# A change to a kernel

A Trainium2 kernel in raw Bass. Each change is traced through the code before it is run; then its result is given, and at the end why.

## The inputs

From the reference program:

~~~python
kernel_name = 'mk_conv_preact_d1_conv_nchw32_8ffce0'
~~~

The reference program's inputs, by name, type and shape:

~~~text
x: float32 [4, 32, 384, 196]
L0_conv_fc1_w: float32 [1536, 384]
L0_conv_fc1_b: float32 [1536]
L0_conv_fc1_gamma: float32 [1536]
L0_conv_fc1_beta: float32 [1536]
L0_conv_fc2_w: float32 [384, 1536]
L0_conv_fc2_b: float32 [384]
L0_conv_fc2_gamma: float32 [384]
L0_conv_fc2_beta: float32 [384]
~~~

## The kernel

This version passes the check below. Parts that the changes do not touch are left out, as marked.

~~~python
from contextlib import ExitStack
import concourse.bass as bass
from concourse import mybir
F32 = mybir.dt.float32
F16 = mybir.dt.float16
F8 = mybir.dt.float8e4
I32 = mybir.dt.int32
ALU = mybir.AluOpType
ACT = mybir.ActivationFunctionType
AX = mybir.AxisListType
T, B, C, H, N = 4, 32, 384, 1536, 196
P = 128
PAIR = 2
G = B // PAIR
PN = PAIR * N
TN = T * PN
KC = C // P
HC = H // P
HP = HC // 2
TAU = 1.5
EPS = 1e-5
KEEP = 1.0 - 1.0 / TAU
XRING = 4
SPIKE_RING = 3
STAGES = 4
UNITS = 6
W_AFTER = (2, 5)
RESIDS = 3
LAST = G - 3
EARLY = LAST - 4
def pair_of(s):
    return (s + G - XRING) % G
ENDS = G - LAST
JOBS = [(s, m) for s in range(LAST) for m in range(HC)]
JOBS += [(s, m) for s in range(LAST, G) for m in range(4)]
JOBS += [(s, m) for m in range(4, HC) for s in range(LAST, G)]
END_JOBS = ENDS * HC
JOB = {sm: j for j, sm in enumerate(JOBS)}
FINAL = [max(i for i in range(END_JOBS) if JOBS[LAST * HC + i][1] // 2 == q) for q in range(HP)]
UNIT_LOADS = {7: 0, 9: 1, 13: 2, 16: 3, 19: 4, 22: 5, 25: 6, 28: 7, 31: 8, 34: 9}
def spiking_mlp(nc, x, fc1_w, fc1_b, fc1_gamma, fc1_beta, fc2_w, fc2_b, fc2_gamma, fc2_beta, out):
    with ExitStack() as ctx:
        def sb(name, shape, dt):
            return ctx.enter_context(nc.sbuf_tensor(name, shape, dt))
        def sem(name):
            return ctx.enter_context(nc.semaphore(name))
        ctx.enter_context(nc.allow_non_contiguous_dma(reason="per-channel parameters, a few KB"))
        w2_hi = sb("w2_hi", [P, HC, C], F16)
        w2_lo = sb("w2_lo", [P, HC, C], F16)
        ident = sb("ident", [P, P], F32)
        ones = sb("ones", [P, P], F32)
        affine1 = sb("affine1", [P, G, 2 * T * KC], F32)
        par1 = sb("par1", [P, 3, HC], F32)
        par2 = sb("par2", [P, 3, KC], F32)
        scale1 = sb("scale1", [P, 2, HC], F32)
        fixed = sb("fixed", [P, 4, HC], F32)
        scale2 = sb("scale2", [P, 2, KC], F32)
        affine2 = sb("affine2", [P, 2, HC], F32)
        tiny = sb("tiny", [P, 12, HC], F32)
        h_moments = sb("h_moments", [P, HC, 2], F32)
        XT = T * KC * PN
        x_mem = sb("x_mem", [P, XRING * XT], F32)
        x_ring = x_mem[:, :].rearrange("p (r t b k n) -> p r t b k n", r=XRING, t=T, b=PAIR, k=KC)
        hid = x_mem[:, :].rearrange("p (u m n) -> p u m n", u=UNITS, m=2)
        SPIKES = KC * TN // 4
        WORDS = 2 * KC * H // 2 + HC * G * T * 6 + SPIKE_RING * SPIKES + STAGES * TN + KC * PN
# ... lines 67 to 88 left out
        w1_nat = mem[:, o:o + HC * C].rearrange("p (m c) -> p m c", m=HC)
        o += HC * C
        w2_nat = mem[:, o:o + KC * H].rearrange("p (k h) -> p k h", k=KC)
# ... lines 92 to 94 left out
        NS = G * T * KC
        stats = spikes2_mem[:, 0:6 * NS]
        mu, m2, tmp_a, tmp_b = (spikes2_mem[:, (6 + i) * NS:(7 + i) * NS] for i in range(4))
        gn_mean, gn_var, gn_rstd, gn_tmp, gn_shift = (
            spikes2_mem[:, 10 * NS + i * G * T:10 * NS + (i + 1) * G * T] for i in range(5))
        h_spill = nc.dram_tensor("h_spill", (G, HC, P, TN), F32, kind="Internal").ap()
        psum = ctx.enter_context(nc.psum_tensor("psum", [P, 8, 512], F32))
        halves = psum[:, :, :].rearrange("p (f t) n -> p f t n", f=2)[:, :, :, 0:PN]
        by_sample = psum[:, :, :].rearrange("p (f t) (b n) -> p f (t b) n", f=2, b=PAIR)[:, :, :, 0:N]
        GN_BANK = 7
        w_loaded = [sem("w1_loaded"), sem("w2_loaded")]
        par1_loaded = sem("par1_loaded")
        par2_loaded = sem("par2_loaded")
        consts_set = sem("consts_set")
# ... lines 109 to 113 left out
        x_loaded = [[sem(f"x_loaded{r}_{t}") for t in range(T)] for r in range(XRING)]
        x_free = sem("x_free")
        dve_step = sem("dve_step")
        gn_sums = sem("gn_sums")
        gn_squared = sem("gn_squared")
        root_in = sem("root_in")
        root_out = sem("root_out")
        affine_part = sem("affine_part")
        affine1_ready = sem("affine1_ready")
        y_act = sem("y_act")
        lif1_step = sem("lif1_step")
# ... lines 125 to 140 left out
        resid_added = [[sem(f"resid_added{r}_{t}") for t in range(T)] for r in range(RESIDS)]
        resid_biased = sem("resid_biased")
        stored = [sem(f"stored{r}") for r in range(RESIDS)]
        def dram(a, t, g):
            return a[t, g * PAIR:(g + 1) * PAIR, :, :].rearrange("b (p k) n -> p b (k n)", k=KC)
        block = ctx.enter_context(nc.Block())
        @block.sync
        def _(sp):
            def load_tile(g, r):
                for t in range(T):
                    sp.dma_start(x_ring[:, r, t, :, :, :].rearrange("p b k n -> p b (k n)"), dram(x, t, g)
                                 ).then_inc(x_loaded[r][t], 16)
            for g in range(G):
                if g >= XRING:
                    sp.wait_ge(x_free, g - XRING + 1)
                load_tile(g, g % XRING)
                if g == W_AFTER[0]:
                    sp.dma_start(w1_nat, fc1_w.rearrange("(m p) c -> p m c", p=P)).then_inc(w_loaded[0], 16)
                if g == W_AFTER[1]:
                    sp.dma_start(w2_nat, fc2_w.rearrange("(p k) h -> p k h", k=KC)).then_inc(w_loaded[1], 16)
            def reload(s):
                if s < G:
                    sp.wait_ge(spikes1_ready, s - XRING + 1)
                    load_tile(pair_of(s), s % XRING)
            def store_hidden(j):
                s, m = JOBS[j]
                sp.wait_ge(g1_read, j + 1)
                sp.dma_start(h_spill[s, m, :, :], stage[:, j % STAGES, :]).then_inc(h_stored[j % STAGES], 16)
            def load_hidden(u):
                n, q = u // HP, u % HP
                if n >= G:
                    return
                for s, m in ((n, 2 * q), (n, 2 * q + 1)):
                    j = JOB[s, m]
                    sp.wait_ge(h_stored[j % STAGES], 16 * (j // STAGES + 1))
                if u < UNITS:
                    sp.wait_ge(spikes1_ready, G)
                else:
                    sp.wait_ge(spikes2_ready, u - UNITS + 1)
                sp.dma_start(hid[:, u % UNITS, :, :], h_spill[n, 2 * q:2 * q + 2, :, :].rearrange("m p n -> p m n")
                             ).then_inc(h_loaded[u % UNITS], 16)
            def load_resid(n):
                sp.wait_ge(stored[n % RESIDS], 16 * T * (n // RESIDS))
                for t in range(T):
                    sp.dma_start(resid[:, n % RESIDS, t * PAIR:(t + 1) * PAIR, :, :].rearrange("p b k n -> p b (k n)"),
                                 dram(x, t, pair_of(n))).then_inc(resid_loaded[n % RESIDS], 16)
            def store_result(n, t):
                sp.dma_start(dram(out, t, pair_of(n)),
                             resid[:, n % RESIDS, t * PAIR:(t + 1) * PAIR, :, :].rearrange("p b k n -> p b (k n)")
                             ).then_inc(stored[n % RESIDS], 16)
            for i, v in enumerate((fc1_b, fc1_gamma, fc1_beta)):
                sp.dma_start(par1[:, i, :], v.rearrange("(m p) -> p m", p=P)).then_inc(par1_loaded, 16)
            reload(XRING)
            for s in range(LAST):
                for m in range(HC):
                    store_hidden(JOB[s, m])
                    if m == 8:
                        reload(s + 1 + XRING)
            for i in range(END_JOBS):
                store_hidden(LAST * HC + i)
                if i in UNIT_LOADS:
                    load_hidden(UNIT_LOADS[i])
            sp.wait_ge(affine2_ready, HP)
            for r in range(STAGES):
                sp.wait_ge(h_stored[r], 16 * len(JOBS) // STAGES)
            load_hidden(UNITS + 4)
            load_hidden(UNITS + 5)
            for n in range(1, G):
# ... lines 209 to 212 left out
                for t in range(T):
                    sp.wait_ge(resid_added[(n - 1) % RESIDS][t], 16 * ((n - 1) // RESIDS + 1))
                    store_result(n - 1, t)
                load_hidden((n + 1) * HP + 4)
# ... lines 217 to 225 left out
        def _(act):
            for i, v in enumerate((fc2_b, fc2_gamma, fc2_beta)):
                act.dma_start(par2[:, i, :], v.rearrange("(p k) -> p k", k=KC)).then_inc(par2_loaded, 16)
            act.wait_ge(w_scales, 1)
            for m in range(HC):
                act.activation(w1_nat[:, m, :], w1_nat[:, m, :], ACT.Copy, scale=scale1[:, 0, m:m + 1]
                               ).then_inc(w_scaled, 1)
            act.wait_ge(w_scales, 2)
            for k in range(KC):
                act.activation(w2_nat[:, k, :], w2_nat[:, k, :], ACT.Copy, scale=scale2[:, 0, k:k + 1]
                               ).then_inc(w_scaled, 1)
            for q in range(9 + HC):
                act.wait_ge(w_transposed, q + 1)
                if q >= 4:
                    act.wait_ge(w_lo_set, q - 3)
                if q < 9:
                    cols, high = 512, w1_hi[:, q // 3, (q % 3) * 512:(q % 3 + 1) * 512]
                else:
                    cols, high = C, w2_hi[:, q - 9, :]
                act.activation(w_turned[:, q % 4, 0:cols], psum[:, q % 4, 0:cols], ACT.Copy).then_inc(w_hi_set, 1)
                act.activation(high, psum[:, q % 4, 0:cols], ACT.Copy).then_inc(w_hi_set, 1)
            def root(n, dst, src):
                act.wait_ge(root_in, n + 1)
                act.activation(dst, src, ACT.Sqrt).then_inc(root_out, 1)
            root(0, gn_rstd, gn_var)
            root(1, tiny[:, 3, 0:KC], tiny[:, 2, 0:KC])
            def normalise(s, e):
                t, k = e // KC, e % KC
                r, g = s % XRING, pair_of(s)
                act.wait_ge(x_loaded[r][t], 16 * (G // XRING + s // XRING))
                act.activation(x_ring[:, r, t, :, k, :], x_ring[:, r, t, :, k, :], ACT.Identity,
                               scale=affine1[:, g, e:e + 1], bias=affine1[:, g, T * KC + e:T * KC + e + 1]
                               ).then_inc(y_act, 1)
            def keep_hidden(j):
                act.wait_ge(g1_done, j + 1)
                if j >= STAGES:
                    act.wait_ge(h_counted, j - STAGES + 1)
                    act.wait_ge(h_stored[j % STAGES], 16 * (j // STAGES))
                act.activation(stage[:, j % STAGES, :].rearrange("p (t n) -> p t n", t=T), halves[:, j % 2, :, :], ACT.Copy
                               ).then_inc(g1_read, 1)
            def scale_hidden(u, i):
                n, m = u // HP, 2 * (u % HP) + i
                act.wait_ge(affine2_ready, u + 1 if n == 0 else HP)
                act.wait_ge(h_loaded[u % UNITS], 16 * (u // UNITS + 1))
                act.activation(hid[:, u % UNITS, i, :], hid[:, u % UNITS, i, :], ACT.Identity,
                               scale=affine2[:, 0, m:m + 1], bias=affine2[:, 1, m:m + 1]).then_inc(h_scaled, 1)
            act.wait_ge(affine1_ready, 1)
            for s in range(2):
                for e in range(T * KC):
                    normalise(s, e)
# ... lines 276 to 281 left out
                        normalise(s + 2, 2 * m)
                        normalise(s + 2, 2 * m + 1)
            def affine2_root(q):
                root(2 + q, tiny[:, 3, 2 * q:2 * q + 2], tiny[:, 2, 2 * q:2 * q + 2])
            for i in range(END_JOBS):
                keep_hidden(LAST * HC + i)
                if i < T * KC // 2:
# ... lines 289 to 300 left out
            def result(n, k):
                e = n * KC + k
                act.wait_ge(g2_done, e + 1)
                if k == 0 and n >= RESIDS:
                    act.wait_ge(stored[n % RESIDS], 16 * T * (n // RESIDS))
                act.activation(resid[:, n % RESIDS, :, k, :], by_sample[:, e % 2, :, :], ACT.Identity,
                               scale=scale2[:, 1, k:k + 1], bias=par2[:, 0, k:k + 1]).then_inc(g2_read, 1)
            for r in range(STAGES):
                act.wait_ge(h_stored[r], 16 * len(JOBS) // STAGES)
            act.wait_ge(affine2_ready, HP)
            for n in range(G - 1):
                for k in range(KC):
# ... lines 313 to 317 left out
                result(n, KC - 1)
            act.wait_ge(resid_loaded[(G - 1) % RESIDS], 16 * T)
            for k in range(KC):
                v = resid[:, (G - 1) % RESIDS, :, k, :]
                act.activation(v, v, ACT.Identity, scale=1.0, bias=par2[:, 0, k:k + 1]).then_inc(resid_biased, 1)
        @block.vector
        def _(dve):
            count = [0]
            def link(ins):
                count[0] += 1
                ins.then_inc(dve_step, 1)
                dve.wait_ge(dve_step, count[0])
            def weight_scales(n, w, sc, rows):
                dve.wait_ge(w_loaded[n], 16)
                big = tiny[:, 0, 0:rows]
                link(dve.tensor_reduce(big, w, AX.X, ALU.max, apply_absolute_value=True))
                link(dve.tensor_scalar(big, big, 2.0 ** -100, None, ALU.max))
                expo = tiny[:, 1, 0:rows].bitcast(I32)
                link(dve.tensor_scalar(expo, big.bitcast(I32), 0x7F800000, None, ALU.bitwise_and))
                link(dve.tensor_scalar(sc[:, 0, :].bitcast(I32), expo, -1.0, float(268 << 23), ALU.mult, ALU.add))
                link(dve.tensor_scalar(sc[:, 1, :].bitcast(I32), expo, float(-(14 << 23)), None, ALU.add))
                dve.sem_inc(w_scales, 1)
            for g in range(G):
                r = g % XRING
                for t in range(T):
                    dve.wait_ge(x_loaded[r][t], 16 * (g // XRING + 1))
                    for k in range(KC):
                        e = (g * T + t) * KC + k
                        ins = dve.bn_stats(stats[:, 6 * e:6 * e + 6], x_ring[:, r, t, :, k, :])
                ins.then_inc(x_free, 1)
                if g == W_AFTER[0] + 2:
                    weight_scales(0, w1_nat, scale1, HC)
                if g == W_AFTER[1] + 2:
                    weight_scales(1, w2_nat, scale2, KC)
            dve.wait_ge(x_free, G)
            st = stats.rearrange("p (s v) -> p v s", v=6)
            link(dve.tensor_tensor(mu, st[:, 1, :], st[:, 4, :], ALU.add))
            link(dve.tensor_scalar(mu, mu, 0.5, None, ALU.mult))
            dve.sem_inc(gn_sums, 1)
            link(dve.tensor_tensor(tmp_a, st[:, 1, :], st[:, 4, :], ALU.subtract))
            link(dve.tensor_tensor(tmp_a, tmp_a, tmp_a, ALU.mult))
            link(dve.tensor_tensor(m2, st[:, 2, :], st[:, 5, :], ALU.add))
            link(dve.scalar_tensor_tensor(out=m2, in0=tmp_a, scalar=PN / 4.0, in1=m2, op0=ALU.mult, op1=ALU.add))
            link(dve.tensor_scalar(m2, m2, 1.0 / PN, None, ALU.mult))
            def by_chunk(v):
                return v.rearrange("p (s k) -> p s k", k=KC)
            def over_chunks(v):
                return v.unsqueeze(2).to_broadcast([P, G * T, KC])
            def over_slots(v):
                return v.unsqueeze(1).to_broadcast([P, G * T, KC])
            def newton_rsqrt(dst, var, tmp, n):
                dve.wait_ge(root_out, n)
                link(dve.reciprocal(dst, dst))
                link(dve.scalar_tensor_tensor(out=tmp, in0=dst, scalar=-0.5, in1=dst, op0=ALU.mult, op1=ALU.mult))
                link(dve.tensor_tensor(tmp, tmp, var, ALU.mult))
                link(dve.scalar_tensor_tensor(out=dst, in0=tmp, scalar=1.5, in1=dst, op0=ALU.add, op1=ALU.mult))
            sums = psum[:, GN_BANK, 0:G * T]
            dve.wait_ge(gn_sums, 2)
            link(dve.tensor_scalar(gn_mean, sums, 1.0 / C, None, ALU.mult))
            link(dve.tensor_tensor(by_chunk(mu), by_chunk(mu), over_chunks(gn_mean), ALU.subtract))
            link(dve.tensor_tensor(tmp_a, mu, mu, ALU.mult))
            link(dve.tensor_tensor(tmp_a, tmp_a, m2, ALU.add))
            dve.sem_inc(gn_sums, 1)
            dve.wait_ge(gn_sums, 4)
            link(dve.tensor_scalar(gn_var, sums, 1.0 / C, EPS, ALU.mult, ALU.add))
            dve.sem_inc(root_in, 1)
            newton_rsqrt(gn_rstd, gn_var, gn_tmp, 1)
            link(dve.tensor_tensor(by_chunk(mu), by_chunk(mu), over_chunks(gn_rstd), ALU.mult))
            bn_mean, bn_var, bn_rstd, bn_tmp, bn_scale = (tiny[:, i, 0:KC] for i in (1, 2, 3, 4, 5))
            link(dve.tensor_reduce(bn_mean, mu.rearrange("p (s k) -> p k s", k=KC), AX.X, ALU.add))
            link(dve.tensor_scalar(bn_mean, bn_mean, 1.0 / (G * T), None, ALU.mult))
            dve.tensor_tensor(gn_tmp, gn_rstd, gn_rstd, ALU.mult).then_inc(gn_squared, 1)
            link(dve.tensor_tensor(by_chunk(tmp_a), by_chunk(mu), over_slots(bn_mean), ALU.subtract))
            dve.wait_ge(gn_squared, 1)
            link(dve.tensor_tensor(by_chunk(tmp_b), by_chunk(m2), over_chunks(gn_tmp), ALU.mult))
            link(dve.tensor_tensor(tmp_a, tmp_a, tmp_a, ALU.mult))
            link(dve.tensor_tensor(tmp_a, tmp_a, tmp_b, ALU.add))
            link(dve.tensor_reduce(bn_var, tmp_a.rearrange("p (s k) -> p k s", k=KC), AX.X, ALU.add))
            link(dve.tensor_scalar(bn_var, bn_var, 1.0 / (G * T), EPS, ALU.mult, ALU.add))
            dve.sem_inc(root_in, 1)
            newton_rsqrt(bn_rstd, bn_var, bn_tmp, 2)
            dve.wait_ge(par2_loaded, 48)
            dve.scalar_tensor_tensor(out=gn_shift, in0=gn_mean, scalar=-1.0, in1=gn_rstd,
                                     op0=ALU.mult, op1=ALU.mult).then_inc(affine_part, 1)
            dve.tensor_tensor(bn_scale, par2[:, 1, :], bn_rstd, ALU.mult).then_inc(affine_part, 1)
            dve.wait_ge(affine_part, 2)
            biases = [affine1[:, :, T * KC + k:2 * T * KC:KC] for k in range(KC)]
            for k, b in enumerate(biases):
                dve.tensor_scalar(b, gn_shift.rearrange("p (g t) -> p g t", g=G), bn_mean[:, k:k + 1],
                                  bn_scale[:, k:k + 1], ALU.subtract, ALU.mult).then_inc(affine_part, 1)
            for k in range(KC):
                dve.tensor_scalar(affine1[:, :, k:T * KC:KC], gn_rstd.rearrange("p (g t) -> p g t", g=G),
                                  bn_scale[:, k:k + 1], 1.0 / TAU, ALU.mult, ALU.mult).then_inc(affine_part, 1)
            dve.wait_ge(affine_part, 2 + KC)
            for k, b in enumerate(biases):
                dve.tensor_scalar(b, b, par2[:, 2, k:k + 1], 1.0 / TAU, ALU.add, ALU.mult).then_inc(affine_part, 1)
            dve.wait_ge(affine_part, 2 + 3 * KC)
            dve.sem_inc(affine1_ready, 1)
            inv = scale1[:, 1, :]
            bias, gamma, beta = par1[:, 0, :], par1[:, 1, :], par1[:, 2, :]
            inv_squared, gain, inv_gain, offset = (fixed[:, i, :] for i in range(4))
            HALF = KC * N
            LIF1_OPS = 2 * PAIR * (T - 1)
            def lif1(s, i):
                r = s % XRING
                t, b = i // (2 * PAIR), i % PAIR
                here = x_ring[:, r, t, b, :, :].rearrange("p k n -> p (k n)")
                after = x_ring[:, r, t + 1, b, :, :].rearrange("p k n -> p (k n)")
                state = lif1_state[:, b * HALF:(b + 1) * HALF]
                if i >= 2:
                    dve.wait_ge(lif1_step, s * LIF1_OPS + i - 1)
                if i % (2 * PAIR) < PAIR:
                    if t == 0:
                        dve.wait_ge(y_act, (s * T + 1) * KC)
                    ins = dve.scalar_tensor_tensor(out=state, in0=here, scalar=1.0, in1=here,
                                                   op0=ALU.is_lt, op1=ALU.mult)
                else:
                    dve.wait_ge(y_act, (s * T + t + 2) * KC)
                    ins = dve.scalar_tensor_tensor(out=after, in0=state, scalar=KEEP, in1=after,
                                                   op0=ALU.mult, op1=ALU.add)
                ins.then_inc(lif1_step, 1)
            def fire1(s):
                if s >= SPIKE_RING:
                    dve.wait_ge(g1_done, (s - SPIKE_RING + 1) * HC)
                dve.wait_ge(lif1_step, (s + 1) * LIF1_OPS)
                dve.tensor_scalar(spikes1[:, s % SPIKE_RING, :, :].rearrange("p k (u n) -> p u k n", n=N),
                                  x_ring[:, s % XRING, :, :, :, :].rearrange("p t b k n -> p (t b) k n"),
                                  1.0, None, ALU.is_ge, saturate=False).then_inc(spikes1_ready, 1)
            def count_hidden(j):
                s, m = JOBS[j]
                dve.wait_ge(g1_read, j + 1)
                for t in range(T):
                    ins = dve.bn_stats(h_stats[:, m, s * T + t, :], stage[:, j % STAGES, t * PN:(t + 1) * PN])
                ins.then_inc(h_counted, 1)
            dve.wait_ge(w_lo_set, 9 + HC)
            for i in range(LIF1_OPS):
                lif1(0, i)
            fire1(0)
            dve.wait_ge(par1_loaded, 48)
            link(dve.tensor_tensor(inv_squared, inv, inv, ALU.mult))
            link(dve.tensor_scalar(gain, gamma, 1.0 / TAU, None, ALU.mult))
            link(dve.tensor_tensor(inv_gain, gain, inv, ALU.mult))
            link(dve.tensor_scalar(offset, beta, 1.0 / TAU, None, ALU.mult))
            def gather_early(m):
                late = h_triplets[:, m, 8 * EARLY - 1, :]
                link(dve.bn_aggr(h_moments[:, m, :], h_triplets[:, m, 0:8 * EARLY, :].rearrange("p s v -> p (s v)")))
                dve.memset(late[:, 0:1], float(EARLY * TN)).then_inc(early_part, 1)
                dve.tensor_copy(late[:, 1:2], h_moments[:, m, 0:1]).then_inc(early_part, 1)
                dve.tensor_scalar(late[:, 2:3], h_moments[:, m, 1:2], float(EARLY * TN), None, ALU.mult
                                  ).then_inc(early_part, 1)
            for s in range(LAST - 1):
                for m in range(HC):
                    count_hidden(JOB[s, m])
                    if s >= EARLY and m % 3 == 2:
                        if s == EARLY and m == 2:
                            dve.wait_ge(h_counted, EARLY * HC)
                        gather_early((s - EARLY) * 4 + m // 3)
                    if m < LIF1_OPS // 2:
# ... lines 476 to 509 left out
            def fire2(u, c):
                n, q = u // HP, u % HP
                dve.wait_ge(lif2_step[c], chain_ops[c])
                if n == 1 and q == 0:
                    dve.wait_ge(g1_done, len(JOBS))
                if n >= 2 and q == 0:
                    dve.wait_ge(g2_done, (n - 1) * KC)
                dve.tensor_scalar(spikes2[n % 2][:, 2 * q:2 * q + 2, :], hid[:, u % UNITS, :, :], 1.0, None, ALU.is_ge,
                                  saturate=False).then_inc(spikes2_ready, 1)
            t2, t3, t4, t5, t6 = (tiny[:, i, :] for i in (2, 3, 4, 5, 6))
            def moments(q):
                at = slice(2 * q, 2 * q + 2)
                for m in range(2 * q, 2 * q + 2):
                    link(dve.bn_aggr(h_moments[:, m, :], h_triplets[:, m, 8 * EARLY - 1:, :].rearrange("p s v -> p (s v)")))
                link(dve.tensor_tensor(t2[:, at], h_moments[:, at, 1], inv_squared[:, at], ALU.mult))
                link(dve.tensor_scalar(t2[:, at], t2[:, at], EPS, None, ALU.add))
                dve.sem_inc(root_in, 1)
                link(dve.tensor_tensor(t5[:, at], h_moments[:, at, 0], inv[:, at], ALU.mult))
                link(dve.tensor_tensor(t5[:, at], t5[:, at], bias[:, at], ALU.add))
                link(dve.tensor_tensor(t5[:, at], bias[:, at], t5[:, at], ALU.subtract))
            def set_affine2(q):
                at = slice(2 * q, 2 * q + 2)
                newton_rsqrt(t3[:, at], t2[:, at], t4[:, at], 3 + q)
                link(dve.tensor_tensor(affine2[:, 0, at], t3[:, at], inv_gain[:, at], ALU.mult))
                link(dve.tensor_tensor(t6[:, at], t3[:, at], gain[:, at], ALU.mult))
                link(dve.tensor_tensor(t5[:, at], t5[:, at], t6[:, at], ALU.mult))
                link(dve.tensor_tensor(affine2[:, 1, at], t5[:, at], offset[:, at], ALU.add))
                dve.sem_inc(affine2_ready, 1)
# ... lines 538 to 561 left out
            def result(n, k):
                e = n * KC + k
                dve.wait_ge(g2_done, e + 1)
                dve.wait_ge(resid_biased, k + 1)
                dve.scalar_tensor_tensor(out=resid[:, n % RESIDS, :, k, :], in0=by_sample[:, e % 2, :, :],
                                         scalar=scale2[:, 1, k:k + 1], in1=resid[:, n % RESIDS, :, k, :],
                                         op0=ALU.mult, op1=ALU.add).then_inc(g2_read, 1)
# ... lines 569 to 581 left out
            for t in range(T):
                at_t = slice(t * PAIR, (t + 1) * PAIR)
                dve.wait_ge(final_done, t + 1)
                dve.scalar_tensor_tensor(out=resid[:, n % RESIDS, at_t, k, :], in0=by_sample[:, half, at_t, :],
                                         scalar=scale2[:, 1, k:k + 1], in1=resid[:, n % RESIDS, at_t, k, :],
                                         op0=ALU.mult, op1=ALU.add).then_inc(final_read, 1)
        @block.gpsimd
        def _(pool):
            pool.memset(ones[:, :], 1.0).then_inc(consts_set, 1)
            pool.memset(ident[:, :], 0.0).then_inc(consts_set, 1)
            pool.wait_ge(consts_set, 2)
            pool.affine_select(out=ident[:, :], in_=ident[:, :], compare_op=ALU.not_equal, fill=1.0, base=0,
                               pattern=[[-1, P]], channel_multiplier=1).then_inc(consts_set, 1)
            for q in range(9 + HC):
                pool.wait_ge(w_hi_set, 2 * (q + 1))
                if q < 9:
                    cols, at_w = 512, (slice(None), q // 3, slice((q % 3) * 512, (q % 3 + 1) * 512))
                    high, low = w1_hi[at_w], w1_lo[at_w]
                else:
                    cols, high, low = C, w2_hi[:, q - 9, :], w2_lo[:, q - 9, :]
                pool.tensor_tensor(low, w_turned[:, q % 4, 0:cols], high, ALU.subtract).then_inc(w_lo_set, 1)
            for n in range(G - 1):
                pool.wait_ge(g2_read, (n + 1) * KC)
                for t in range(T):
                    pool.dma_start(resid[:, n % RESIDS, t * PAIR:(t + 1) * PAIR, :, :].rearrange("p b k n -> p b (k n)"),
                                   dram(x, t, pair_of(n)), accum_op=ALU.add).then_inc(resid_added[n % RESIDS][t], 16)
        @block.tensor
        def _(pe):
            pe.wait_ge(consts_set, 3)
            for q in range(9 + HC):
                if q >= 4:
                    pe.wait_ge(w_hi_set, 2 * (q - 3))
                if q < 9:
                    pe.wait_ge(w_scaled, 4 * (q % 3 + 1))
                    for i in range(4):
                        ins = pe.transpose(psum[:, q % 4, i * P:(i + 1) * P],
                                           w1_nat[:, 4 * (q % 3) + i, q // 3:C:KC], ident[:, :])
                else:
                    pe.wait_ge(w_scaled, HC + KC)
                    m = q - 9
                    for k in range(KC):
                        ins = pe.transpose(psum[:, q % 4, k * P:(k + 1) * P], w2_nat[:, k, m * P:(m + 1) * P],
                                           ident[:, :])
                ins.then_inc(w_transposed, 1)
            for n, v in enumerate((mu, tmp_a)):
                pe.wait_ge(gn_sums, 2 * n + 1)
                for k in range(KC):
                    ins = pe.matmul(psum[:, GN_BANK, 0:G * T], ones[:, :], v.rearrange("p (s k) -> p k s", k=KC)[:, k, :],
                                    start=(k == 0), stop=(k == KC - 1))
                ins.then_inc(gn_sums, 1)
            pe.wait_ge(w_hi_set, 2 * (9 + HC))
            pe.wait_ge(w_lo_set, 9 + HC)
            for j, (s, m) in enumerate(JOBS):
                if m == 0 or s >= LAST:
                    pe.wait_ge(spikes1_ready, s + 1)
                if j >= 2:
                    pe.wait_ge(g1_read, j - 1)
                n = 0
                for w in (w1_hi, w1_lo):
                    for k in range(KC):
# ... lines 642 to 645 left out
                        n += 1
                ins.then_inc(g1_done, 1)
            def second_product(n, k, q0, q1, times=range(T)):
                e = n * KC + k
# ... lines 650 to 673 left out
_INS = ["x", "L0_conv_fc1_w", "L0_conv_fc1_b", "L0_conv_fc1_gamma", "L0_conv_fc1_beta",
        "L0_conv_fc2_w", "L0_conv_fc2_b", "L0_conv_fc2_gamma", "L0_conv_fc2_beta"]
def kernel(**inputs):
# ... lines 677 to 681 left out
    for name in _INS:
        a = np.ascontiguousarray(inputs[name])
        arrays[f"in_{name}"] = a
        args.append(nc.dram_tensor(f"in_{name}", a.shape, mybir.dt.from_np(a.dtype), kind="ExternalInput").ap())
    args.append(nc.dram_tensor("out_0", (T, B, C, N), F32, kind="ExternalOutput").ap())
# ... lines 687 to 690 left out
~~~

## The check

Each version is built for the chip and then run in the instruction-level simulator with its race detector on. The run must end, and the outputs must be finite and agree with the reference within bounds. A version can fail by a data race, a semaphore race, a deadlock, NaN or inf, wrong values, a read of memory that it has not written, or a refusal by the build. The simulator fills memory that was never written with NaN and refuses most reads of bytes that still belong to an earlier tile. The race detector takes semaphore waits and drains, with what follows from them, as order. Queue order serves between TensorE's matmuls and transposes, except in the row-tile case below; on another engine it does not order a compute instruction's write after an earlier compute instruction's read, whatever the distance. It also counts as data races, when nothing orders them, two engines on one PSUM bank and 32-partition quadrant, reads included; two matmuls from different row tiles of one tiling mode into one bank and quadrant; and two Pool instructions in which different Q7 cores both read or both write the same 16 partitions, the cores being counted from each operand's start partition. A wait on an engine's compute instruction covers its earlier compute instructions. Most reads of SBUF or PSUM bytes last written under another tensor's name are refused, padding included.

## Change 1, to the kernel above

~~~diff
--- before.py
+++ after.py
@@ -24,7 +24,9 @@
 SPIKE_RING = 3
 STAGES = 4
 UNITS = 6
-W_AFTER = (2, 5)
+W_PARTS = {(2, t): (0, t) for t in range(4)}
+W_PARTS.update({(5, t): (1, t) for t in range(KC)})
+W1_PART = HC // 4
 RESIDS = 3
 LAST = G - 3
 EARLY = LAST - 4
@@ -49,11 +51,13 @@
         w2_lo = sb("w2_lo", [P, HC, C], F16)
         ident = sb("ident", [P, P], F32)
         ones = sb("ones", [P, P], F32)
+        eps = sb("eps", [P, 1], F32)
         affine1 = sb("affine1", [P, G, 2 * T * KC], F32)
         par1 = sb("par1", [P, 3, HC], F32)
         par2 = sb("par2", [P, 3, KC], F32)
         scale1 = sb("scale1", [P, 2, HC], F32)
         fixed = sb("fixed", [P, 4, HC], F32)
+        beta1 = sb("beta1", [P, KC], F32)[:, :]
         scale2 = sb("scale2", [P, 2, KC], F32)
         affine2 = sb("affine2", [P, 2, HC], F32)
         tiny = sb("tiny", [P, 12, HC], F32)
@@ -101,8 +105,9 @@
         psum = ctx.enter_context(nc.psum_tensor("psum", [P, 8, 512], F32))
         halves = psum[:, :, :].rearrange("p (f t) n -> p f t n", f=2)[:, :, :, 0:PN]
         by_sample = psum[:, :, :].rearrange("p (f t) (b n) -> p f (t b) n", f=2, b=PAIR)[:, :, :, 0:N]
-        GN_BANK = 7
-        w_loaded = [sem("w1_loaded"), sem("w2_loaded")]
+        GN_BANK = 6
+        w_loaded = [[sem(f"w1_loaded{i}") for i in range(4)], [sem(f"w2_loaded{i}") for i in range(KC)]]
+        w_peaks = sem("w_peaks")
         par1_loaded = sem("par1_loaded")
         par2_loaded = sem("par2_loaded")
         consts_set = sem("consts_set")
@@ -115,10 +120,10 @@
         x_free = sem("x_free")
         dve_step = sem("dve_step")
         gn_sums = sem("gn_sums")
-        gn_squared = sem("gn_squared")
+        bn_sums = sem("bn_sums")
+        var_out = sem("var_out")
         root_in = sem("root_in")
         root_out = sem("root_out")
-        affine_part = sem("affine_part")
         affine1_ready = sem("affine1_ready")
         y_act = sem("y_act")
         lif1_step = sem("lif1_step")
@@ -141,23 +146,31 @@
         resid_added = [[sem(f"resid_added{r}_{t}") for t in range(T)] for r in range(RESIDS)]
         resid_biased = sem("resid_biased")
         stored = [sem(f"stored{r}") for r in range(RESIDS)]
+        def w_part(n, i):
+            if n == 0:
+                rows = slice(i * W1_PART, (i + 1) * W1_PART)
+                return w1_nat[:, rows, :], fc1_w.rearrange("(m p) c -> p m c", p=P)[:, rows, :], rows
+            return w2_nat[:, i:i + 1, :], fc2_w.rearrange("(p k) h -> p k h", k=KC)[:, i:i + 1, :], slice(i, i + 1)
         def dram(a, t, g):
             return a[t, g * PAIR:(g + 1) * PAIR, :, :].rearrange("b (p k) n -> p b (k n)", k=KC)
         block = ctx.enter_context(nc.Block())
         @block.sync
         def _(sp):
+            def load_piece(g, r, t):
+                sp.dma_start(x_ring[:, r, t, :, :, :].rearrange("p b k n -> p b (k n)"), dram(x, t, g)
+                             ).then_inc(x_loaded[r][t], 16)
             def load_tile(g, r):
                 for t in range(T):
-                    sp.dma_start(x_ring[:, r, t, :, :, :].rearrange("p b k n -> p b (k n)"), dram(x, t, g)
-                                 ).then_inc(x_loaded[r][t], 16)
+                    load_piece(g, r, t)
             for g in range(G):
                 if g >= XRING:
                     sp.wait_ge(x_free, g - XRING + 1)
-                load_tile(g, g % XRING)
-                if g == W_AFTER[0]:
-                    sp.dma_start(w1_nat, fc1_w.rearrange("(m p) c -> p m c", p=P)).then_inc(w_loaded[0], 16)
-                if g == W_AFTER[1]:
-                    sp.dma_start(w2_nat, fc2_w.rearrange("(p k) h -> p k h", k=KC)).then_inc(w_loaded[1], 16)
+                for t in range(T):
+                    load_piece(g, g % XRING, t)
+                    if (g, t) in W_PARTS:
+                        n, i = W_PARTS[g, t]
+                        here, there, rows = w_part(n, i)
+                        sp.dma_start(here, there).then_inc(w_loaded[n][i], 16)
             def reload(s):
                 if s < G:
                     sp.wait_ge(spikes1_ready, s - XRING + 1)
@@ -188,10 +201,11 @@
                 sp.dma_start(dram(out, t, pair_of(n)),
                              resid[:, n % RESIDS, t * PAIR:(t + 1) * PAIR, :, :].rearrange("p b k n -> p b (k n)")
                              ).then_inc(stored[n % RESIDS], 16)
-            for i, v in enumerate((fc1_b, fc1_gamma, fc1_beta)):
-                sp.dma_start(par1[:, i, :], v.rearrange("(m p) -> p m", p=P)).then_inc(par1_loaded, 16)
             reload(XRING)
             for s in range(LAST):
+                if s == 1:
+                    for i, v in enumerate((fc1_b, fc1_gamma, fc1_beta)):
+                        sp.dma_start(par1[:, i, :], v.rearrange("(m p) -> p m", p=P)).then_inc(par1_loaded, 16)
                 for m in range(HC):
                     store_hidden(JOB[s, m])
                     if m == 8:
@@ -244,14 +258,19 @@
                     cols, high = C, w2_hi[:, q - 9, :]
                 act.activation(w_turned[:, q % 4, 0:cols], psum[:, q % 4, 0:cols], ACT.Copy).then_inc(w_hi_set, 1)
                 act.activation(high, psum[:, q % 4, 0:cols], ACT.Copy).then_inc(w_hi_set, 1)
-            def root(n, dst, src):
-                act.wait_ge(root_in, n + 1)
-                act.activation(dst, src, ACT.Sqrt).then_inc(root_out, 1)
-            root(0, gn_rstd, gn_var)
-            root(1, tiny[:, 3, 0:KC], tiny[:, 2, 0:KC])
+            act.wait_ge(consts_set, 4)
+            act.wait_ge(gn_sums, 4)
+            act.activation(gn_rstd, psum[:, GN_BANK + 1, 0:G * T], ACT.Sqrt, scale=0.25 / C, bias=eps[:, 0:1]
+                           ).then_inc(root_out, 1)
+            act.activation(gn_var, psum[:, GN_BANK + 1, 0:G * T], ACT.Identity, scale=0.25 / C, bias=eps[:, 0:1]
+                           ).then_inc(var_out, 1)
+            act.wait_ge(bn_sums, 1)
+            act.activation(tiny[:, 3, 0:KC], tiny[:, 7, 0:KC], ACT.Sqrt, scale=0.25 / (G * T), bias=eps[:, 0:1]
+                           ).then_inc(root_out, 1)
             def normalise(s, e):
                 t, k = e // KC, e % KC
                 r, g = s % XRING, pair_of(s)
+                act.wait_ge(affine1_ready, 1 if s == 0 else 2 if s < XRING else 3)
                 act.wait_ge(x_loaded[r][t], 16 * (G // XRING + s // XRING))
                 act.activation(x_ring[:, r, t, :, k, :], x_ring[:, r, t, :, k, :], ACT.Identity,
                                scale=affine1[:, g, e:e + 1], bias=affine1[:, g, T * KC + e:T * KC + e + 1]
@@ -269,7 +288,6 @@
                 act.wait_ge(h_loaded[u % UNITS], 16 * (u // UNITS + 1))
                 act.activation(hid[:, u % UNITS, i, :], hid[:, u % UNITS, i, :], ACT.Identity,
                                scale=affine2[:, 0, m:m + 1], bias=affine2[:, 1, m:m + 1]).then_inc(h_scaled, 1)
-            act.wait_ge(affine1_ready, 1)
             for s in range(2):
                 for e in range(T * KC):
                     normalise(s, e)
@@ -282,7 +300,9 @@
                         normalise(s + 2, 2 * m)
                         normalise(s + 2, 2 * m + 1)
             def affine2_root(q):
-                root(2 + q, tiny[:, 3, 2 * q:2 * q + 2], tiny[:, 2, 2 * q:2 * q + 2])
+                at = slice(2 * q, 2 * q + 2)
+                act.wait_ge(root_in, q + 1)
+                act.activation(tiny[:, 3, at], tiny[:, 2, at], ACT.Sqrt).then_inc(root_out, 1)
             for i in range(END_JOBS):
                 keep_hidden(LAST * HC + i)
                 if i < T * KC // 2:
@@ -327,12 +347,15 @@
                 count[0] += 1
                 ins.then_inc(dve_step, 1)
                 dve.wait_ge(dve_step, count[0])
-            def weight_scales(n, w, sc, rows):
-                dve.wait_ge(w_loaded[n], 16)
-                big = tiny[:, 0, 0:rows]
-                link(dve.tensor_reduce(big, w, AX.X, ALU.max, apply_absolute_value=True))
+            def weight_peak(n, i):
+                here, _, rows = w_part(n, i)
+                dve.wait_ge(w_loaded[n][i], 16)
+                dve.tensor_reduce(tiny[:, n, rows], here, AX.X, ALU.max, apply_absolute_value=True).then_inc(w_peaks, 1)
+            def weight_scales(n, sc, rows):
+                dve.wait_ge(w_peaks, 4 if n == 0 else 4 + KC)
+                big = tiny[:, n, 0:rows]
                 link(dve.tensor_scalar(big, big, 2.0 ** -100, None, ALU.max))
-                expo = tiny[:, 1, 0:rows].bitcast(I32)
+                expo = tiny[:, 2 + n, 0:rows].bitcast(I32)
                 link(dve.tensor_scalar(expo, big.bitcast(I32), 0x7F800000, None, ALU.bitwise_and))
                 link(dve.tensor_scalar(sc[:, 0, :].bitcast(I32), expo, -1.0, float(268 << 23), ALU.mult, ALU.add))
                 link(dve.tensor_scalar(sc[:, 1, :].bitcast(I32), expo, float(-(14 << 23)), None, ALU.add))
@@ -344,23 +367,22 @@
                     for k in range(KC):
                         e = (g * T + t) * KC + k
                         ins = dve.bn_stats(stats[:, 6 * e:6 * e + 6], x_ring[:, r, t, :, k, :])
-                ins.then_inc(x_free, 1)
-                if g == W_AFTER[0] + 2:
-                    weight_scales(0, w1_nat, scale1, HC)
-                if g == W_AFTER[1] + 2:
-                    weight_scales(1, w2_nat, scale2, KC)
+                    if t == T - 1:
+                        ins.then_inc(x_free, 1)
+                    if (g, t) in W_PARTS:
+                        n, i = W_PARTS[g, t]
+                        weight_peak(n, i)
+                        if n == 0 and i == 3:
+                            weight_scales(0, scale1, HC)
+                        if n == 1 and i == KC - 1:
+                            weight_scales(1, scale2, KC)
+                            dve.wait_ge(par2_loaded, 48)
+                            link(dve.tensor_scalar(beta1, par2[:, 2, :], 1.0 / TAU, None, ALU.mult))
             dve.wait_ge(x_free, G)
-            st = stats.rearrange("p (s v) -> p v s", v=6)
-            link(dve.tensor_tensor(mu, st[:, 1, :], st[:, 4, :], ALU.add))
-            link(dve.tensor_scalar(mu, mu, 0.5, None, ALU.mult))
-            dve.sem_inc(gn_sums, 1)
-            link(dve.tensor_tensor(tmp_a, st[:, 1, :], st[:, 4, :], ALU.subtract))
-            link(dve.tensor_tensor(tmp_a, tmp_a, tmp_a, ALU.mult))
-            link(dve.tensor_tensor(m2, st[:, 2, :], st[:, 5, :], ALU.add))
-            link(dve.scalar_tensor_tensor(out=m2, in0=tmp_a, scalar=PN / 4.0, in1=m2, op0=ALU.mult, op1=ALU.add))
-            link(dve.tensor_scalar(m2, m2, 1.0 / PN, None, ALU.mult))
             def by_chunk(v):
                 return v.rearrange("p (s k) -> p s k", k=KC)
+            def by_tile(v):
+                return v.rearrange("p (g t) -> p g t", g=G)
             def over_chunks(v):
                 return v.unsqueeze(2).to_broadcast([P, G * T, KC])
             def over_slots(v):
@@ -369,50 +391,58 @@
                 dve.wait_ge(root_out, n)
                 link(dve.reciprocal(dst, dst))
                 link(dve.scalar_tensor_tensor(out=tmp, in0=dst, scalar=-0.5, in1=dst, op0=ALU.mult, op1=ALU.mult))
+                dve.wait_ge(var_out, 1)
                 link(dve.tensor_tensor(tmp, tmp, var, ALU.mult))
                 link(dve.scalar_tensor_tensor(out=dst, in0=tmp, scalar=1.5, in1=dst, op0=ALU.add, op1=ALU.mult))
+            st = stats.rearrange("p (s v) -> p v s", v=6)
             sums = psum[:, GN_BANK, 0:G * T]
+            link(dve.tensor_tensor(mu, st[:, 1, :], st[:, 4, :], ALU.add))
+            dve.sem_inc(gn_sums, 1)
+            link(dve.tensor_tensor(tmp_a, st[:, 1, :], st[:, 4, :], ALU.subtract))
+            link(dve.tensor_tensor(tmp_a, tmp_a, tmp_a, ALU.mult))
+            link(dve.tensor_tensor(m2, st[:, 2, :], st[:, 5, :], ALU.add))
+            link(dve.scalar_tensor_tensor(out=m2, in0=tmp_a, scalar=PN / 4.0, in1=m2, op0=ALU.mult, op1=ALU.add))
             dve.wait_ge(gn_sums, 2)
-            link(dve.tensor_scalar(gn_mean, sums, 1.0 / C, None, ALU.mult))
-            link(dve.tensor_tensor(by_chunk(mu), by_chunk(mu), over_chunks(gn_mean), ALU.subtract))
+            link(dve.scalar_tensor_tensor(out=by_chunk(mu), in0=over_chunks(sums), scalar=-1.0 / C, in1=by_chunk(mu),
+                                          op0=ALU.mult, op1=ALU.add))
             link(dve.tensor_tensor(tmp_a, mu, mu, ALU.mult))
-            link(dve.tensor_tensor(tmp_a, tmp_a, m2, ALU.add))
+            link(dve.scalar_tensor_tensor(out=tmp_a, in0=m2, scalar=4.0 / PN, in1=tmp_a, op0=ALU.mult, op1=ALU.add))
             dve.sem_inc(gn_sums, 1)
-            dve.wait_ge(gn_sums, 4)
-            link(dve.tensor_scalar(gn_var, sums, 1.0 / C, EPS, ALU.mult, ALU.add))
-            dve.sem_inc(root_in, 1)
+            link(dve.tensor_scalar(gn_mean, sums, 0.5 / C, None, ALU.mult))
             newton_rsqrt(gn_rstd, gn_var, gn_tmp, 1)
+            bn_sum, bn_var, bn_rstd, bn_tmp, bn_scale, bn_square, bn_shift = (tiny[:, i, 0:KC] for i in (1, 2, 3, 4, 5, 7, 8))
             link(dve.tensor_tensor(by_chunk(mu), by_chunk(mu), over_chunks(gn_rstd), ALU.mult))
-            bn_mean, bn_var, bn_rstd, bn_tmp, bn_scale = (tiny[:, i, 0:KC] for i in (1, 2, 3, 4, 5))
-            link(dve.tensor_reduce(bn_mean, mu.rearrange("p (s k) -> p k s", k=KC), AX.X, ALU.add))
-            link(dve.tensor_scalar(bn_mean, bn_mean, 1.0 / (G * T), None, ALU.mult))
-            dve.tensor_tensor(gn_tmp, gn_rstd, gn_rstd, ALU.mult).then_inc(gn_squared, 1)
-            link(dve.tensor_tensor(by_chunk(tmp_a), by_chunk(mu), over_slots(bn_mean), ALU.subtract))
-            dve.wait_ge(gn_squared, 1)
+            link(dve.tensor_reduce(bn_sum, mu.rearrange("p (s k) -> p k s", k=KC), AX.X, ALU.add))
+            link(dve.tensor_tensor(gn_tmp, gn_rstd, gn_rstd, ALU.mult))
+            link(dve.scalar_tensor_tensor(out=by_chunk(tmp_a), in0=over_slots(bn_sum), scalar=-1.0 / (G * T),
+                                          in1=by_chunk(mu), op0=ALU.mult, op1=ALU.add))
             link(dve.tensor_tensor(by_chunk(tmp_b), by_chunk(m2), over_chunks(gn_tmp), ALU.mult))
             link(dve.tensor_tensor(tmp_a, tmp_a, tmp_a, ALU.mult))
-            link(dve.tensor_tensor(tmp_a, tmp_a, tmp_b, ALU.add))
-            link(dve.tensor_reduce(bn_var, tmp_a.rearrange("p (s k) -> p k s", k=KC), AX.X, ALU.add))
-            link(dve.tensor_scalar(bn_var, bn_var, 1.0 / (G * T), EPS, ALU.mult, ALU.add))
-            dve.sem_inc(root_in, 1)
+            link(dve.scalar_tensor_tensor(out=tmp_a, in0=tmp_b, scalar=4.0 / PN, in1=tmp_a, op0=ALU.mult, op1=ALU.add))
+            link(dve.tensor_reduce(bn_square, tmp_a.rearrange("p (s k) -> p k s", k=KC), AX.X, ALU.add))
+            dve.sem_inc(bn_sums, 1)
+            link(dve.tensor_scalar(bn_var, bn_square, 0.25 / (G * T), EPS, ALU.mult, ALU.add))
+            link(dve.scalar_tensor_tensor(out=gn_shift, in0=gn_mean, scalar=-1.0, in1=gn_rstd, op0=ALU.mult, op1=ALU.mult))
             newton_rsqrt(bn_rstd, bn_var, bn_tmp, 2)
-            dve.wait_ge(par2_loaded, 48)
-            dve.scalar_tensor_tensor(out=gn_shift, in0=gn_mean, scalar=-1.0, in1=gn_rstd,
-                                     op0=ALU.mult, op1=ALU.mult).then_inc(affine_part, 1)
-            dve.tensor_tensor(bn_scale, par2[:, 1, :], bn_rstd, ALU.mult).then_inc(affine_part, 1)
-            dve.wait_ge(affine_part, 2)
-            biases = [affine1[:, :, T * KC + k:2 * T * KC:KC] for k in range(KC)]
-            for k, b in enumerate(biases):
-                dve.tensor_scalar(b, gn_shift.rearrange("p (g t) -> p g t", g=G), bn_mean[:, k:k + 1],
-                                  bn_scale[:, k:k + 1], ALU.subtract, ALU.mult).then_inc(affine_part, 1)
-            for k in range(KC):
-                dve.tensor_scalar(affine1[:, :, k:T * KC:KC], gn_rstd.rearrange("p (g t) -> p g t", g=G),
-                                  bn_scale[:, k:k + 1], 1.0 / TAU, ALU.mult, ALU.mult).then_inc(affine_part, 1)
-            dve.wait_ge(affine_part, 2 + KC)
-            for k, b in enumerate(biases):
-                dve.tensor_scalar(b, b, par2[:, 2, k:k + 1], 1.0 / TAU, ALU.add, ALU.mult).then_inc(affine_part, 1)
-            dve.wait_ge(affine_part, 2 + 3 * KC)
-            dve.sem_inc(affine1_ready, 1)
+            link(dve.scalar_tensor_tensor(out=bn_scale, in0=bn_rstd, scalar=1.0 / TAU, in1=par2[:, 1, :],
+                                          op0=ALU.mult, op1=ALU.mult))
+            link(dve.scalar_tensor_tensor(out=bn_shift, in0=bn_sum, scalar=-0.5 / (G * T), in1=bn_scale,
+                                          op0=ALU.mult, op1=ALU.mult))
+            link(dve.tensor_tensor(bn_shift, bn_shift, beta1, ALU.add))
+            def set_affine1(g0, g1):
+                shape = [P, g1 - g0, T, KC]
+                scale, shift = (affine1[:, g0:g1, i * T * KC:(i + 1) * T * KC].rearrange("p g (t k) -> p g t k", k=KC)
+                                for i in range(2))
+                rstd, moved = (by_tile(v)[:, g0:g1, :].unsqueeze(3).to_broadcast(shape) for v in (gn_rstd, gn_shift))
+                gain1, offset1 = (v.unsqueeze(1).unsqueeze(1).to_broadcast(shape) for v in (bn_scale, bn_shift))
+                dve.tensor_tensor(scale, rstd, gain1, ALU.mult).then_inc(dve_step, 1)
+                dve.tensor_tensor(shift, moved, gain1, ALU.mult).then_inc(dve_step, 1)
+                count[0] += 2
+                dve.wait_ge(dve_step, count[0])
+                dve.tensor_tensor(shift, shift, offset1, ALU.add).then_inc(affine1_ready, 1)
+            set_affine1(pair_of(0), pair_of(0) + 1)
+            set_affine1(pair_of(1), G)
+            set_affine1(0, pair_of(0))
             inv = scale1[:, 1, :]
             bias, gamma, beta = par1[:, 0, :], par1[:, 1, :], par1[:, 2, :]
             inv_squared, gain, inv_gain, offset = (fixed[:, i, :] for i in range(4))
@@ -453,11 +483,6 @@
             for i in range(LIF1_OPS):
                 lif1(0, i)
             fire1(0)
-            dve.wait_ge(par1_loaded, 48)
-            link(dve.tensor_tensor(inv_squared, inv, inv, ALU.mult))
-            link(dve.tensor_scalar(gain, gamma, 1.0 / TAU, None, ALU.mult))
-            link(dve.tensor_tensor(inv_gain, gain, inv, ALU.mult))
-            link(dve.tensor_scalar(offset, beta, 1.0 / TAU, None, ALU.mult))
             def gather_early(m):
                 late = h_triplets[:, m, 8 * EARLY - 1, :]
                 link(dve.bn_aggr(h_moments[:, m, :], h_triplets[:, m, 0:8 * EARLY, :].rearrange("p s v -> p (s v)")))
@@ -466,6 +491,12 @@
                 dve.tensor_scalar(late[:, 2:3], h_moments[:, m, 1:2], float(EARLY * TN), None, ALU.mult
                                   ).then_inc(early_part, 1)
             for s in range(LAST - 1):
+                if s == EARLY - 1:
+                    dve.wait_ge(par1_loaded, 48)
+                    link(dve.tensor_tensor(inv_squared, inv, inv, ALU.mult))
+                    link(dve.tensor_scalar(gain, gamma, 1.0 / TAU, None, ALU.mult))
+                    link(dve.tensor_tensor(inv_gain, gain, inv, ALU.mult))
+                    link(dve.tensor_scalar(offset, beta, 1.0 / TAU, None, ALU.mult))
                 for m in range(HC):
                     count_hidden(JOB[s, m])
                     if s >= EARLY and m % 3 == 2:
@@ -592,6 +623,7 @@
             pool.wait_ge(consts_set, 2)
             pool.affine_select(out=ident[:, :], in_=ident[:, :], compare_op=ALU.not_equal, fill=1.0, base=0,
                                pattern=[[-1, P]], channel_multiplier=1).then_inc(consts_set, 1)
+            pool.memset(eps[:, :], EPS).then_inc(consts_set, 1)
             for q in range(9 + HC):
                 pool.wait_ge(w_hi_set, 2 * (q + 1))
                 if q < 9:
@@ -626,7 +658,7 @@
             for n, v in enumerate((mu, tmp_a)):
                 pe.wait_ge(gn_sums, 2 * n + 1)
                 for k in range(KC):
-                    ins = pe.matmul(psum[:, GN_BANK, 0:G * T], ones[:, :], v.rearrange("p (s k) -> p k s", k=KC)[:, k, :],
+                    ins = pe.matmul(psum[:, GN_BANK + n, 0:G * T], ones[:, :], v.rearrange("p (s k) -> p k s", k=KC)[:, k, :],
                                     start=(k == 0), stop=(k == KC - 1))
                 ins.then_inc(gn_sums, 1)
             pe.wait_ge(w_hi_set, 2 * (9 + HC))
~~~

### Trace

1. The hunks in order.
 - Constants: `W_AFTER` gives way to `W_PARTS` ((2,0..3) to w1 parts 0..3, (5,0..2) to w2 parts 0..2), `W1_PART = 3`.
 - SBUF: `eps` [P,1] and `beta1` [P,3] are added.
 - `GN_BANK` becomes 6; `w_loaded` becomes 4+3 semaphores; `w_peaks`, `bn_sums`, `var_out` come, `gn_squared` and `affine_part` go.
 - SP: split weight loads; `par1` loads move to s == 1.
 - ACT: roots read PSUM bank 7 and `tiny[:, 7]` with `eps` as bias; `affine1_ready` is waited on inside `normalise`; `affine2_root` waits `root_in` at q+1.
 - DVE: `weight_peak`, new scaling of the moments, `set_affine1` in three ranges, `fixed` computed at s == EARLY-1.
 - Pool: `eps` memset. PE: `GN_BANK + n`.

2. Weight parts. w1 part i covers rows 3i..3i+2, so i = 0..3 gives 0..11 of HC = 12. w2 parts are rows 0, 1, 2. Source and destination shapes are [P,3,384] and [P,1,1536]. Each part has its own semaphore reaching 16 once. Can SP and DVE block each other? At g=2 SP has no `x_free` wait. At g=5 it needs `x_free` 2, given by tile 1. DVE meets part (5,0) after x piece (5,0), the order in which SP issues them. No cycle exists.

3. Peaks. `tensor_reduce(tiny[:, n, rows], ...)` writes [P,3] four times, then `w_peaks >= 4` precedes `big`. For n=1 the count is 4+3 = 7, after all three. `expo` uses rows 2 and 3. ACT rewrites `w1_nat` only after `w_scales` 1, which follows the `w_peaks` wait and the links, so the reductions have finished reading and all four DMAs have landed. `x_free` is still raised once per tile, on the bn_stats at t = 3; sixteen tiles give 16.

4. `beta1` is written after `par2_loaded` 48 (three ACT-queue DMAs issued at ACT's start) and linked. Its first read is the last `bn_shift` op. `par2[:, 1, :]` is read after the same wait.

5. `consts_set`: Pool increments are ones 1, ident 2, select 3, eps 4. Can PE's wait for 3 be met by `eps` without the select? Both come from one engine, the select earlier, and a wait on an instruction covers earlier ones. ACT waits for 4 before using `eps[:, 0:1]`. A [P,1] bias with an immediate scale matches what the Trainium skill's ScalarE page (Activation LUTs) gives: scale and bias as immediates or per-partition pointers.

6. `gn_sums`: DVE 1; PE waits 1, makes it 2; DVE waits 2 before its second `sem_inc`, giving 3; PE waits 3, makes it 4; ACT waits 4. Every increment is preceded by the previous one.
 - `mu` is overwritten after `gn_sums` 2, when the first PE read has ended.
 - `tmp_a` is read by PE in the second round. DVE's old wait for 4 is gone. The next DVE write of `tmp_a` comes after `newton_rsqrt` waits `root_out` 1, and ACT raised that after waiting `gn_sums` 4. The order holds through ACT.

7. Banks. The first sum lies in bank 6, the second in bank 7. While PE writes bank 7, DVE reads bank 6 for `gn_mean`; two banks, so the collision rule on the Trainium skill's PSUM page is not touched. ACT reads bank 7 twice after 4, and DVE no longer reads it. Transposes use banks 0..3. The first product into banks 4..7 is j=1, after `spikes1_ready` 1, which needs `y_act`, which ACT raises after both bank-7 reads; DVE's bank-6 reads are linked before that. The op on `over_chunks(sums)` has one PSUM input and `mu` in SBUF, which is within the limit of one.

8. Values. `mu` = 2·mean. Bank 6 = 2C·group mean. `mu - sums/C` = 2d. `tmp_a` = 4d² + 4·m2/PN, so bank 7 = 4C·var, and `scale=0.25 / C` plus eps gives var + eps. `gn_mean` uses 0.5/C. Then `mu` = 2dr and `bn_sum` = 2·sum, centred by 1/(GT) to twice the deviation. Squared plus 4/PN·m2·r² it is 4·variance, undone by 0.25/(GT). `bn_shift` = -0.5/(GT)·bn_sum·bn_scale + beta/TAU. The final scale is r·gamma·rstd/TAU and shift `gn_shift`·gain + offset. This equals the old formula, TAU included.

9. Newton. ACT writes `gn_rstd` (`root_out` 1) and `gn_var` (`var_out` 1); DVE waits for `var_out` before reading `var`. In the second call `bn_var` comes from DVE, linked, and `root_out` 2 comes after `bn_sums` 1. ACT writes `tiny[:, 3]` only then, and DVE's `expo` use of it is long finished. `root_in` is now raised only in `moments`: value q+1, waited at q+1. `root_out` becomes 3+q, as `set_affine2` asks.

10. `set_affine1`. `pair_of(0)` = 12, so the ranges are 12..12, 13..15, 0..11, raising `affine1_ready` to 1, 2, 3. `normalise` waits 1 for s=0 (pair 12), 2 for s=1..3 (13..15), 3 for s=4..15 (0..11). All match. Within a call both products are waited for by `dve_step` before `shift` is added; the scale precedes the raising instruction. Operands are partition plus three free dims, [g, 4, 3]; the Trainium skill's DVE scalar-operand page names the tensor_tensor layout as three 3-D patterns, and its SBUF page keeps the partition count apart from the step pairs, so three free dims fit.

11. Does removing the final `affine_part` wait leave late reads exposed? Within a call `gn_rstd`, `gn_shift` and `bn_scale` are read only by the two products, which are waited for. The last add reads `bn_shift` in `tiny[:, 8]`; the printed later code writes rows 2..6. Later links cover it anyway. No race is found.

12. `par1`. SP issues at s=1 after the stores of s=0; DVE waits 48 at s = 8. SP needs only `g1_read` up to 12 to get there, independent of the DVE point. Outside the block that sets them, `gain`, `inv_squared`, `inv_gain` and `offset` are first used, in the printed lines, by `moments` and `set_affine2`, after s=8.

13. Space grows by 16 bytes of payload, and the total cannot be formed. The kernel, lif2 and second_product are partly left out; their lines are not guessed at.

14. Weighing. No printed line gives a race, a cycle or a changed value. The riskiest new access is PE's read of `tmp_a` against DVE's later overwrite, closed by `dve.wait_ge(root_out, n)` through ACT's `gn_sums` 4. Rounding changes near the spike threshold and unseen lines are the remaining risk. The forecast is a pass.

Verdict before the run: it passes the check (chance of passing: 87 in 100).

### Result

The version passed the check. It also gave the right result on a Trainium2 chip.

## Why change 1 passed

A near version failed with a data race:

~~~text
PsumBankConflict: PSUM bank conflict (core 0): DVE READ(psum) and the earlier PE WRITE(psum) both use PSUM bank 7, partitions 0-31, and nothing orders them: the earlier instruction is PE instruction #78 and engine DVE is only synchronized with PE instructions through #75.
Prior Instruction I-7106 :  PE Matmult out=[dt.float32@psum_set+3648:[[4096, 128], [1, 64]]] in=[dt.float32@spikes2_mem_set+1538:[[4704, 128], [3, 64]], dt.float32@ones_set:[[128, 128], [1, 128]]] start_tensor_calc=False stop_tensor_calc=True tile_size=(128, 128) tile_position=(0, 0)  update:S[gn_sums]++1
[cut]
~~~

From that version to this one (the hunks that bear on the fault; one other is left out):

~~~diff
--- before.py
+++ after.py
@@ -106,5 +106,5 @@
         halves = psum[:, :, :].rearrange("p (f t) n -> p f t n", f=2)[:, :, :, 0:PN]
         by_sample = psum[:, :, :].rearrange("p (f t) (b n) -> p f (t b) n", f=2, b=PAIR)[:, :, :, 0:N]
-        GN_BANK = 7
+        GN_BANK = 6
         w_loaded = [[sem(f"w1_loaded{i}") for i in range(4)], [sem(f"w2_loaded{i}") for i in range(KC)]]
         w_peaks = sem("w_peaks")
@@ -260,6 +261,8 @@
             act.wait_ge(consts_set, 4)
             act.wait_ge(gn_sums, 4)
-            act.activation(gn_rstd, psum[:, GN_BANK, G * T:2 * G * T], ACT.Sqrt, scale=0.25 / C, bias=eps[:, 0:1]
+            act.activation(gn_rstd, psum[:, GN_BANK + 1, 0:G * T], ACT.Sqrt, scale=0.25 / C, bias=eps[:, 0:1]
                            ).then_inc(root_out, 1)
+            act.activation(gn_var, psum[:, GN_BANK + 1, 0:G * T], ACT.Identity, scale=0.25 / C, bias=eps[:, 0:1]
+                           ).then_inc(var_out, 1)
             act.wait_ge(bn_sums, 1)
             act.activation(tiny[:, 3, 0:KC], tiny[:, 7, 0:KC], ACT.Sqrt, scale=0.25 / (G * T), bias=eps[:, 0:1]
@@ -389,8 +392,9 @@
                 link(dve.reciprocal(dst, dst))
                 link(dve.scalar_tensor_tensor(out=tmp, in0=dst, scalar=-0.5, in1=dst, op0=ALU.mult, op1=ALU.mult))
+                dve.wait_ge(var_out, 1)
                 link(dve.tensor_tensor(tmp, tmp, var, ALU.mult))
                 link(dve.scalar_tensor_tensor(out=dst, in0=tmp, scalar=1.5, in1=dst, op0=ALU.add, op1=ALU.mult))
             st = stats.rearrange("p (s v) -> p v s", v=6)
-            sums, squares = (psum[:, GN_BANK, i * G * T:(i + 1) * G * T] for i in range(2))
+            sums = psum[:, GN_BANK, 0:G * T]
             link(dve.tensor_tensor(mu, st[:, 1, :], st[:, 4, :], ALU.add))
             dve.sem_inc(gn_sums, 1)
@@ -406,6 +410,4 @@
             dve.sem_inc(gn_sums, 1)
             link(dve.tensor_scalar(gn_mean, sums, 0.5 / C, None, ALU.mult))
-            dve.wait_ge(gn_sums, 4)
-            link(dve.tensor_scalar(gn_var, squares, 0.25 / C, EPS, ALU.mult, ALU.add))
             newton_rsqrt(gn_rstd, gn_var, gn_tmp, 1)
             bn_sum, bn_var, bn_rstd, bn_tmp, bn_scale, bn_square, bn_shift = (tiny[:, i, 0:KC] for i in (1, 2, 3, 4, 5, 7, 8))
@@ -657,5 +659,5 @@
                 pe.wait_ge(gn_sums, 2 * n + 1)
                 for k in range(KC):
-                    ins = pe.matmul(psum[:, GN_BANK, n * G * T:(n + 1) * G * T], ones[:, :], v.rearrange("p (s k) -> p k s", k=KC)[:, k, :],
+                    ins = pe.matmul(psum[:, GN_BANK + n, 0:G * T], ones[:, :], v.rearrange("p (s k) -> p k s", k=KC)[:, k, :],
                                     start=(k == 0), stop=(k == KC - 1))
                 ins.then_inc(gn_sums, 1)
~~~

The tightest place is the second PE sum. After `dve.sem_inc(gn_sums, 1)` brings `gn_sums` to 3, PE starts the second group of matmuls while DVE, with no wait, runs `gn_mean` from `sums`. In this version `psum[:, GN_BANK + n, 0:G * T]` with `GN_BANK = 6` puts the second sum in bank 7, while `sums` stays in bank 6, so the two engines use different banks. DVE does not read bank 7 in this phase. ACT does, twice, after `act.wait_ge(gn_sums, 4)`, and hands the variance over through `var_out`.

In the near version both sums shared bank 7, at columns 0-63 and 64-127. The message names a DVE read against PE instruction #78, with DVE synchronized only through #75: #78 is the last matmul of the second sum, since `psum_set+3648` is column 64 of bank 7 and `spikes2_mem_set+1538` is `tmp_a` at k = 2. #75, three matmuls earlier, is the last of the first sum. The read is `gn_mean`, the only DVE read of that bank between raising `gn_sums` to 3 and that version's `dve.wait_ge(gn_sums, 4)`. Disjoint columns do not help. The deciding rule is in the message and in the Trainium skill's PSUM page: two engines on one bank and quadrant collide whatever the address. The kernel before the change read `gn_mean` after `gn_sums` 2 and linked it before raising 3, and the second sum only after 4.

The trace in hindsight. The forecast was right. Step 7 decided it: it saw PE writing bank 7 while DVE reads bank 6 for `gn_mean`, the overlap that failed in the near version. Step 9 closed the handover of `gn_var` through `var_out`. The counts of step 3 hold, 4 and 4+3 = 7. Step 11 speaks only of the printed later code, which does write rows 2 to 6; the left-out lines it could not judge. Step 12 is false in one point: "SP needs only `g1_read` up to 12" leaves out the `spikes1_ready` waits of `reload(XRING)` and of `reload(s + 1 + XRING)` at s = 0, for 1 and 2. DVE raises both before its wait at s = 8, because PE needs `spikes1_ready` 2 for the products of s = 1 that DVE counts before then, so the conclusion stands. Step 10 left operand legality to its own reading; the build accepted it. Step 13 formed no space total; the build found room. The left-out parts raised no fault in the run.

To carry over. When a wait between two engines' uses of PSUM is removed so they may overlap, check that they touch different banks or quadrants, since separate columns of one bank still collide.
